# A change to a kernel

A Trainium2 kernel in raw Bass. Each change is traced through the code before it is run; then its result is given, and at the end why.

## The inputs

From the reference program:

~~~python
kernel_name = 'mk_xattn_ffn_d4_seqx_r8_1b00a1'
~~~

The reference program's inputs, by name, type and shape:

~~~text
x: float32 [32, 56, 128]
ctx_1024: float32 [32, 1500, 128]
mask_BxS2_ik0: int32 [32, 1500]
mask_BxS2_bk0: bool [32, 1500]
L0_xattn_Wq: float32 [128, 128]
L0_xattn_bq: float32 [128]
L0_xattn_Wk: float32 [128, 128]
L0_xattn_bk: float32 [128]
L0_ffn_gate_w: float32 [8, 128]
L0_ffn_gate_b: float32 [8]
L0_ffn_w1: float32 [8, 512, 128]
L0_ffn_b1: float32 [8, 512]
L0_ffn_w2: float32 [8, 128, 512]
L0_ffn_b2: float32 [8, 128]
L1_xattn_Wq: float32 [128, 128]
L1_xattn_bq: float32 [128]
L1_xattn_Wk: float32 [128, 128]
L1_xattn_bk: float32 [128]
L1_xattn_Wv: float32 [128, 128]
L1_xattn_bv: float32 [128]
L1_xattn_Wo: float32 [128, 128]
L1_xattn_bo: float32 [128]
L1_ffn_gate_w: float32 [128, 8]
L1_ffn_gate_b: float32 [8]
L1_ffn_w1: float32 [8, 128, 512]
L1_ffn_b1: float32 [8, 512]
L1_ffn_w2: float32 [8, 512, 128]
L1_ffn_b2: float32 [8, 128]
L2_xattn_w_q: float32 [128, 128]
L2_xattn_w_k: float32 [128, 128]
L2_xattn_w_v: float32 [128, 128]
L2_xattn_w_o: float32 [128, 128]
L2_ffn_w1: float32 [128, 512]
L2_ffn_b1: float32 [512]
L2_ffn_w2: float32 [512, 128]
L2_ffn_b2: float32 [128]
L3_xattn_ln_x_w: float32 [128]
L3_xattn_ln_x_b: float32 [128]
L3_xattn_ln_l_w: float32 [128]
L3_xattn_ln_l_b: float32 [128]
L3_xattn_Wq: float32 [128, 512]
L3_xattn_Wkv: float32 [128, 1024]
L3_xattn_q_scale: float32 [64]
L3_xattn_k_scale: float32 [64]
L3_xattn_Wo: float32 [512, 128]
L3_xattn_ln_o_w: float32 [128]
L3_xattn_ln_o_b: float32 [128]
L3_ffn_gate_w: float32 [2, 128]
L3_ffn_w1: float32 [2, 128, 512]
L3_ffn_b1: float32 [2, 512]
L3_ffn_w2: float32 [2, 512, 128]
L3_ffn_b2: float32 [2, 128]
L3_ffn_sw1: float32 [128, 512]
L3_ffn_sb1: float32 [512]
L3_ffn_sw2: float32 [512, 128]
L3_ffn_sb2: float32 [128]
~~~

## The kernel

This version passes the check below. Parts that the changes do not touch are left out, as marked.

~~~python
from contextlib import ExitStack
import concourse.bass as bass
from concourse import mybir
F32 = mybir.dt.float32
F32R = mybir.dt.float32r
I32 = mybir.dt.int32
ALU = mybir.AluOpType
ACT = mybir.ActivationFunctionType
AX = mybir.AxisListType
B, SQ, D = 32, 56, 128
SK = 1500
KT = 12
KP = SK // KT
TOK = B * SQ
NCH = 4
CH = TOK // NCH
NKC = 3
KC = SK // NKC
E, HID = 8, 512
HT = HID // D
TT = TOK // D
H16, DK = 16, 8
NG, HG = 2, 8
GF = HG * DK
GC = HG * SQ
HQ = H16 * SQ
RW = 2 * SQ
RT = HQ // RW
H8, DH = 8, 64
HQ3 = H8 * SQ
LN_EPS, L2_EPS = 1e-5, 1e-12
MAGIC = 12582912.0
MASKED = -1e9
MASKED_PARTS = (-999817216.0, -182784.0)
NEVER = -1e30
class Shared:
    norms = scaled_steps = products = loads = 0
def bcast(ap, n, at):
    shape = list(ap.shape)
    return ap.unsqueeze(at).broadcast_to(shape[:at] + [n] + shape[at:])
def one_ahead(eng, first, step, last):
    first(0, 0, 0)
    step(0, 0, 0)
    step(1, 1, 0)
    with eng.Fori(1, B // 2 - 1) as j:
        step(j * 2, 0, j)
        step(j * 2 + 1, 1, j)
    step(B - 2, 0, B // 2 - 1)
    last(B - 1, 1, B // 2 - 1)
# ... lines 50 to 53 left out
def wait(eng, sem, value):
    if not isinstance(value, int) or value > 0:
        eng.wait_ge(sem, value)
def plain(eng, s):
    eng.wait_ge(s.x_loaded, 16)
def start_at_one(nc, sems):
    with nc.Block() as block:
        @block.sync
        def _(sp):
            for sem in sems:
                sp.sem_inc(sem, 1)
def clear(nc, sems):
    with nc.Block() as block:
        @block.gpsimd
        def _(pool):
            for sem in sems:
                pool.sem_clear(sem)
def batch_of(b):
    return bass.ds(b * SQ, SQ)
def setup(nc, s, a):
    zeroed, consts_made = s.zeroed, s.consts_made
    with nc.Block() as block:
        @block.sync
        def _(sp):
            sp.dma_start(s.x_T[:, :], a["x_T"]).then_inc(s.x_loaded, 16)
            sp.wait_ge(s.x_loaded, 16)
        @block.gpsimd
        def _(pool):
            nc.gpsimd.memset(s.ident[:, :], 0.0).then_inc(zeroed, 1)
            pool.wait_ge(zeroed, 1)
            nc.gpsimd.affine_select(out=s.ident[:, :], in_=s.ident[:, :], compare_op=ALU.not_equal, fill=1.0,
                                    base=0, pattern=[[-1, D]], channel_multiplier=1).then_inc(consts_made, 1)
        @block.vector
        def _(dve):
            nc.vector.memset(s.ones[:, :], 1.0).then_inc(consts_made, 1)
            nc.vector.memset(s.average[:, :], 1.0 / D).then_inc(consts_made, 1)
            nc.vector.memset(s.eps[:, :], LN_EPS).then_inc(consts_made, 1)
            nc.vector.memset(s.eps_squared[:, :], LN_EPS * LN_EPS).then_inc(consts_made, 1)
def layer_norm(nc, s, name, src, dst, weight=None, bias=None, add_to=None, on_sync=None, on_pool=None,
# ... lines 93 to 97 left out
    tiles = [list(range(4 * c, min(4 * c + 4, TT))) for c in range(NCH)]
    def cols(t, c):
# ... lines 100 to 104 left out
        block = ctx.enter_context(nc.Block())
# ... lines 106 to 109 left out
            def _(sp):
                on_sync(sp)
        if on_pool is not None:
            @block.gpsimd
            def _(pool):
                on_pool(pool)
# ... lines 116 to 168 left out
        def _(pe):
            n = 0
            for i, (dst, w, src, bias, scale) in enumerate(pairs):
                if i:
                    pe.wait_ge(s.product_taken, n0 + n)
                for c in range(NCH):
                    nc.tensor.matmul(s.ps[0:w.shape[1], n % 8, 0:CH], w, src[:, c * CH:(c + 1) * CH],
                                     start=True, stop=True).then_inc(s.product_made, 1)
                    n += 1
# ... lines 178 to 187 left out
def load(nc, s, pairs):
    s.loads += len(pairs)
    with nc.Block() as block:
        @block.sync
        def _(sp):
            for dst, src in pairs:
                sp.dma_start(dst, src).then_inc(s.loaded, 16)
            sp.wait_ge(s.loaded, 16 * s.loads)
def attention_one_head(nc, s, a, norm):
# ... lines 197 to 199 left out
    with ExitStack() as ctx:
        def sb(name, shape, dt=F32):
            return ctx.enter_context(nc.sbuf_tensor(f"a0_{name}", shape, dt))
        sems = []
        def sem(name):
            sems.append(ctx.enter_context(nc.semaphore(f"a0_{name}")))
            return sems[-1]
# ... lines 207 to 211 left out
        chunk_max, row_max, shift = sb("chunk_max", [D, NKC]), sb("row_max", [D, 1]), sb("shift", [D, 1])
# ... lines 213 to 216 left out
        weights_loaded, padded, q_made, q_taken, qk_made, qk_taken, qbk_made, qbk_taken = (
            sem(n) for n in ("weights_loaded", "padded", "q_made", "q_taken", "qk_made", "qk_taken", "qbk_made",
                             "qbk_taken"))
# ... lines 220 to 223 left out
        probs_turned, turned_taken, mixed, scaled, out_turned, added, stats_made = (
# ... lines 225 to 234 left out
            def _(sp):
                for dst, src in ((wq[:, :], "L0_WqT"), (wk[:, :], "L0_Wk"), (bias[:, 0:1], "L0_bq"),
                                 (bias[:, 1:2], "L0_bk")):
                    sp.dma_start(dst, a[src]).then_inc(weights_loaded, 16)
                for b in range(2):
                    load_T(sp, b)
            @block.gpsimd
            def _(pool):
                nc.gpsimd.memset(q_pad[:, :, :], 0.0).then_inc(padded, 1)
        norm()
        batches = ExitStack()
        block = batches.enter_context(nc.Block())
# ... lines 247 to 261 left out
        def _(pe):
# ... lines 263 to 301 left out
            def mix(j):
# ... lines 303 to 307 left out
                for t in range(KT):
                    if t % TG == 0:
                        pe.wait_ge(turned_taken, j * NKC + t // TG + 1)
                    for u in range(2):
                        mm = nc.tensor.matmul(s.ps[QP * u:QP * u + QP, 6, 0:D], probs_T[:, t, QP * u:QP * u + QP],
                                              ctx_N[(2 * j + u) % NB][:, t, :], start=(t == 0), stop=(t == KT - 1),
                                              skip_group_check=True)
# ... lines 315 to 350 left out
        def _(dve):
            dve.wait_ge(weights_loaded, 64)
            dve.wait_ge(padded, 1)
            for c in range(NCH):
                dve.wait_ge(q_made, c + 1)
                nc.vector.tensor_scalar(q_pad[:, 8 * c:8 * c + 8, 0:SQ],
                                        s.ps[:, c, 0:CH].rearrange("d (b q) -> d b q", q=SQ), bias[:, 0:1], 1.0 / 32,
                                        ALU.add, ALU.mult).then_inc(q_taken, 1)
            dve.wait_ge(qbk_made, 1)
            nc.vector.tensor_copy(qbk[:, :], s.ps[:, 0, 0:PAIRS]).then_inc(qbk_taken, 1)
            def shifts(j):
# ... lines 362 to 366 left out
                nc.vector.tensor_reduce(row_max[:, :], chunk_max[:, :], AX.X, ALU.max, negate=True).then_inc(maxed, 1)
# ... lines 368 to 374 left out
            def scale(j):
# ... lines 376 to 379 left out
                nc.vector.tensor_scalar(out[:, :], s.ps[:, 6, 0:D], inv[:, 0:1], None, ALU.mult).then_inc(scaled, 1)
            def invert(j):
                dve.wait_ge(probs_made, j * NKC + NKC)
                nc.vector.tensor_reduce(row_sum[:, :], chunk_sum[:, :], AX.X, ALU.add).then_inc(summed, 1)
# ... lines 384 to 386 left out
                nc.vector.reciprocal(inv[:, :], row_sum[:, :]).then_inc(inverted, 1)
            def add(j):
                dve.wait_ge(out_turned, j + 1)
                cols = s.x_T[:, j * 2 * SQ:(j + 1) * 2 * SQ].rearrange("d (u q) -> d u q", u=2)
                nc.vector.tensor_tensor(cols, cols, s.ps[:, 7, 0:D].rearrange("d (u q) -> d u q", u=2)[:, :, 0:SQ],
                                        ALU.add).then_inc(added, 1)
# ... lines 393 to 400 left out
                    take_stats(2 * j - 1)
                    scale(j - 1)
                if j < PAIRS:
                    invert(j)
                if j:
                    add(j - 1)
                if j < PAIRS:
                    take_stats(2 * j)
# ... lines 409 to 414 stand in the diff
        sems = []
# ... lines 416 to 476 stand in the diff
                def chain(ins):
# ... lines 478 to 499 stand in the diff
                    chain(nc.vector.scalar_tensor_tensor(logits[:, :, :], won[:, :, :], -1e38, logits[:, :, :],
# ... lines 501 to 587 stand in the diff
    GR, GC4 = HPG * DK, HPG * SQ
    KQ = 3 * GR
    SHIFT = KQ + (2 if masked else 0)
    KS = SHIFT + 2
    NQ, NKB, NPR, GT = 3, 3, 6, 3
    PAIRS, SINGLES = RT, RT // 2
    ROWS = PAIRS + SINGLES
    PIECES = 12
    before_scores = [("rows", 1, 0), ("rows", 1, 1)]
    step_items = [[("rows", 1, n)] for n in range(2, ROWS)] + [[], []]
    step_items[1].append(("values", 1, 0))
    step_items[3].append(("values", 1, 1))
# ... lines 600 to 602 left out
    def of_batch(b, items):
        return [(kind, b + ahead, n) for kind, ahead, n in items if 0 <= b + ahead < B]
    prologue = [("keys", 0, n) for n in range(2)] + [("values", 0, n) for n in range(2)]
# ... lines 606 to 613 left out
    place = {item: k for k, item in enumerate(scratch)}
    made = {item: k + 1 for k, item in enumerate(scratch)}
# ... lines 616 to 635 left out
    with ExitStack() as ctx:
        def sb(name, shape, dt=F32, on=ctx):
            return on.enter_context(nc.sbuf_tensor(f"{layer}a_{name}", shape, dt))
        sems = []
        def sem(name):
            sems.append(ctx.enter_context(nc.semaphore(f"{layer}a_{name}")))
            return sems[-1]
# ... lines 643 to 648 left out
        q_dram = nc.dram_tensor(f"{layer}_q", [3, D, TOK], F32, kind="Internal").ap()
        valid = s.xn
        if masked:
            neg_dram = nc.dram_tensor(f"{layer}_neg", [B, 2, SK], F32, kind="Internal").ap()
            valid_dram = nc.dram_tensor(f"{layer}_valid", [B, SK], F32, kind="Internal").ap()
# ... lines 654 to 670 left out
        ones_set, products, scratch_dve, scratch_act = (
            sem(n) for n in ("ones_set", "products", "scratch_dve", "scratch_act"))
# ... lines 673 to 679 left out
        weights_loaded, mask_loaded, quads_loaded, zeroed, cut, prep, q_product, q_made, q_split = (
            sem(n) for n in ("weights_loaded", "mask_loaded", "quads_loaded", "zeroed", "cut", "prep", "q_product",
                             "q_made", "q_split"))
# ... lines 683 to 686 left out
        def load_first(sp):
# ... lines 688 to 703 left out
        def set_first(pool):
# ... lines 705 to 711 left out
            nc.gpsimd.affine_select(out=head_mask[:, :], in_=head_mask[:, :], compare_op=ALU.is_ge, fill=0.0,
                                    base=0, pattern=[[-DK, H16]], channel_multiplier=1).then_inc(cut, 1)
            pool.wait_ge(cut, 1)
            nc.gpsimd.affine_select(out=head_mask[:, :], in_=head_mask[:, :], compare_op=ALU.is_ge, fill=0.0,
                                    base=DK - 1, pattern=[[DK, H16]], channel_multiplier=-1).then_inc(cut, 1)
# ... lines 717 to 725 left out
        norm(on_sync=load_first, on_pool=set_first, squares=heads_out[:, 3, :])
        batches = ExitStack()
        block = batches.enter_context(nc.Block())
        @block.sync
        def _(sp):
# ... lines 731 to 770 left out
            def store_terms(first, chunks):
                sp.wait_ge(q_split, first + chunks)
                cols = slice(first * CH, (first + chunks) * CH)
# ... lines 774 to 1101 left out
def output_projection(nc, s, name, heads_out, wo_quad, bv_quad, bias):
    with ExitStack() as ctx:
        biased, product_made, added = (ctx.enter_context(nc.semaphore(f"{name}_{n}"))
                                       for n in ("biased", "product_made", "added"))
        blocks = ExitStack()
        block = blocks.enter_context(nc.Block())
        @block.tensor
        def _(pe):
            for c in range(NCH):
                pe.wait_ge(biased, c + 1)
                for g in range(4):
                    mm = nc.tensor.matmul(s.ps[:, c, 0:CH], wo_quad[:, g, :], heads_out[:, g, c * CH:(c + 1) * CH],
                                          start=(g == 0), stop=(g == 3))
                mm.then_inc(product_made, 1)
        @block.gpsimd
        def _(pool):
            for c in range(NCH):
                cols = heads_out[:, :, c * CH:(c + 1) * CH]
                nc.gpsimd.tensor_tensor(cols, cols, bcast(bv_quad[:, :], CH, 2), ALU.add).then_inc(biased, 1)
        @block.vector
        def _(dve):
            for c in range(NCH):
                dve.wait_ge(product_made, c + 1)
                nc.vector.scalar_tensor_tensor(s.x_T[:, c * CH:(c + 1) * CH], s.ps[:, c, 0:CH], bias,
                                               s.x_T[:, c * CH:(c + 1) * CH], ALU.add, ALU.add).then_inc(added, 1)
# ... lines 1127 to 1130 left out
        def sb(name, shape, dt=F32):
            return ctx.enter_context(nc.sbuf_tensor(f"q2_{name}", shape, dt))
        def sem(name):
            return ctx.enter_context(nc.semaphore(f"q2_{name}"))
        w1, w2, b1, b2 = sb("w1", [D, HID]), sb("w2", [D, HT, D]), sb("b1", [D, HT]), sb("b2", [D, 1])
# ... lines 1136 to 1139 left out
        weights, ready, hidden_made, scaled, cut, ends, sloped, joined, out_made = (
            sem(n) for n in ("weights", "ready", "hidden_made", "scaled", "cut", "ends", "sloped", "joined", "out_made"))
# ... lines 1142 to 1147 left out
        norm(on_sync=load_weights)
        block = ctx.enter_context(nc.Block())
# ... lines 1150 to 1190 left out
        def _(pool):
            for c in range(NCH):
                y0_c, y1_c, rest = y0[c % 2], y1[c % 2], clamped[c % 2]
                pool.wait_ge(ends, c * 2 + 2)
                nc.gpsimd.tensor_tensor(y1_c[:, :, :], y1_c[:, :, :], y0_c[:, :, :], ALU.subtract).then_inc(sloped, 1)
                pool.wait_ge(sloped, c * 2 + 1)
                pool.wait_ge(cut, c * CUTS + 5)
                nc.gpsimd.tensor_tensor(y1_c[:, :, :], y1_c[:, :, :], rest[:, :, :], ALU.mult).then_inc(sloped, 1)
# ... lines 1199 to 1253 left out
        def sb(name, shape, dt=F32):
            return ctx.enter_context(nc.sbuf_tensor(f"r3_{name}", shape, dt))
        def sem(name):
            return ctx.enter_context(nc.semaphore(f"r3_{name}"))
        w1, w2, b1, b2 = sb("w1", [D, NE, HID]), sb("w2", [D, NE * HT, D]), sb("b1", [D, NE * HT]), sb("b2", [D, NE])
        gate, gates = sb("gate", [D, 2]), sb("gates", [D, 2, D])
        bias = sb("bias", [D, 1])
        second = sb("second", [D, CH])
        routed_x = sb("routed_x", [D, 2, CH])
        hidden = sb("hidden", [D, 4, CH])
# ... lines 1264 to 1267 left out
        ready, gates_made, second_taken, route, hidden_made, hidden_taken, out_made, out_taken = (
            sem(n) for n in ("ready", "gates_made", "second_taken", "route", "hidden_made", "hidden_taken",
                             "out_made", "out_taken"))
        start_at_one(nc, [route, second_taken, out_taken, hidden_taken, out_made, hidden_made])
        NT = NE * HT
        block = ctx.enter_context(nc.Block())
# ... lines 1274 to 1334 left out
def attention_latents(nc, s, a):
    with ExitStack() as ctx:
        def sb(name, shape, dt=F32):
            return ctx.enter_context(nc.sbuf_tensor(f"l3_{name}", shape, dt))
        def sem(name):
            return ctx.enter_context(nc.semaphore(f"l3_{name}"))
# ... lines 1341 to 1354 left out
        loaded, columns_loaded, weights_loaded, others_loaded = (
            sem(n) for n in ("loaded", "columns_loaded", "weights_loaded", "others_loaded"))
        bias_made, bias_taken, rounded, rests = sem("bias_made"), sem("bias_taken"), sem("rounded"), sem("rests")
# ... lines 1358 to 1404 left out
                def _(pool):
                    for n, (whole, hi, lo) in enumerate(((wk, wk_hi, wk_lo), (latents, lat_hi, lat_lo))):
                        pool.wait_ge(rounded, n + 1)
                        nc.gpsimd.tensor_tensor(lo[:, :], whole[:, :], hi[:, :].bitcast(F32), ALU.subtract)\
                            .then_inc(rests, 1)
# ... lines 1410 to 1535 left out
        T = KT + 1
        NG = KT // 4
        LEAD = 4
        loop_space = ExitStack()
        def space(name, shape, dt=F32):
            return loop_space.enter_context(nc.sbuf_tensor(f"l3_{name}", shape, dt))
# ... lines 1542 to 1547 left out
        norms = space("norms", [KP, T, H8])
# ... lines 1549 to 1551 left out
        S = [space(f"S{u}", [KP, T, HQ3]) for u in range(2)]
# ... lines 1553 to 1578 left out
        block = batches.enter_context(nc.Block())
        @block.sync
        def _(sp):
            for b in range(1, B):
                sp.wait_ge(z_made, b)
                load_rows(sp, b)
# ... lines 1585 to 1848 left out
        def _(dve):
# ... lines 1850 to 1866 left out
            def scale_scores(b, i):
# ... lines 1868 to 1875 left out
                if t < KT:
                    ins = nc.vector.scalar_tensor_tensor(*heads_of, neg_cols[:, b, t:t + 1], factors, ALU.add, ALU.mult)
                else:
                    ins = nc.vector.tensor_tensor(*heads_of, factors, ALU.mult)
# ... lines 1880 to 1931 left out
            nc.vector.memset(norms[:, :, :], 1.0).then_inc(init, 1)
            dve.wait_ge(init, 1)
            center_latents(0)
            for b in range(-1, B):
# ... lines 1936 to 1962 left out
                elif b >= 1:
# ... lines 1964 to 1970 left out
        layer_norm(nc, s, "l3o", latents, s.xn, affine[:, 4:5], affine[:, 5:6], add_to=s.x_T)
def build(nc, a, out_T):
    with ExitStack() as ctx:
        def sb(name, shape, dt=F32):
            return ctx.enter_context(nc.sbuf_tensor(name, shape, dt))
        def sem(name):
            return ctx.enter_context(nc.semaphore(name))
        s = Shared()
        s.ps = ctx.enter_context(nc.psum_tensor("ps", [D, 8, 512], F32))
        s.x_T, s.xn, s.ident, s.ones = sb("x_T", [D, TOK]), sb("xn", [D, TOK]), sb("ident", [D, D]), sb("ones", [D, D])
        s.average, s.eps, s.eps_squared = sb("average", [D, D]), sb("eps", [D, 1]), sb("eps_squared", [D, 1])
        s.ctx_stats = sb("ctx_stats", [KP, B, KT, 6])
        s.means_made, s.centred, s.squared, s.vars_made, s.std_made, s.inverted, s.spread_made, s.scaled = (
            sem(n) for n in ("means_made", "centred", "squared", "vars_made", "std_made", "inverted", "spread_made",
                             "scaled"))
        s.product_made, s.product_taken, s.loaded, s.x_loaded, s.zeroed, s.consts_made = (
            sem(n) for n in ("product_made", "product_taken", "loaded", "x_loaded", "zeroed", "consts_made"))
        stored = sem("stored")
        def normalized(phase, **beside):
            layer_norm(nc, s, f"norm{phase}", s.x_T, s.xn, **beside)
        def run(phase, stage, *args):
            normalized(phase)
# ... lines 1993 to 2001 stand in the diff
        run(7, routed)
        with nc.Block() as block:
            @block.sync
            def _(sp):
                sp.dma_start(out_T, s.x_T[:, :]).then_inc(stored, 16)
                sp.wait_ge(stored, 16)
def _layouts(i, np):
    def by_tile(m):
        m = m.reshape((B, KP, KT) + m.shape[2:])
        return np.ascontiguousarray(np.moveaxis(m, (2, 1), (-2, -1))).reshape((B,) + m.shape[3:] + (SK,))
    a = {"x_T": i["x"].reshape(TOK, D).T, "ctx_N": i["ctx_1024"], "ctx_T": by_tile(i["ctx_1024"]),
# ... lines 2013 to 2025 left out
    a["L0_w1"] = i["L0_ffn_w1"].transpose(2, 0, 1).reshape(D, E * HID)
    a["L0_w2"] = i["L0_ffn_w2"].reshape(E, D, HT, D).transpose(3, 0, 2, 1).reshape(D, E * HT * D)
    a["L1_w1"] = i["L1_ffn_w1"].transpose(1, 0, 2).reshape(D, E * HID)
    a["L1_w2"] = i["L1_ffn_w2"].reshape(E, HT, D, D).transpose(2, 0, 1, 3).reshape(D, E * HT * D)
    for n in ("L0", "L1"):
        a[f"{n}_gate_b"] = i[f"{n}_ffn_gate_b"][None, :]
# ... lines 2032 to 2067 left out
~~~

## The check

Each version is built for the chip and then run in the instruction-level simulator with its race detector on. The run must end, and the outputs must be finite and agree with the reference within bounds. A version can fail by a data race, a semaphore race, a deadlock, NaN or inf, wrong values, a read of memory that it has not written, or a refusal by the build. The simulator fills memory that was never written with NaN and refuses most reads of bytes that still belong to an earlier tile.

## Change 1, to the kernel above

~~~diff
--- before.py
+++ after.py
@@ -409,6 +409,12 @@
         batches.close()
         clear(nc, sems)
 def mixture(nc, s, a, layer, norm, top2):
+    WS = 2 * HID + HT
+    CHOICES = 2 if top2 else 1
+    NS = TT * CHOICES + E - 1
+    GROUP = 4
+    NG = (NS + GROUP - 1) // GROUP
+    LOADS = [range(n, min(n + 2 * GROUP, NS)) for n in range(0, NS, 2 * GROUP)]
     with ExitStack() as ctx:
         def sb(name, shape, dt=F32):
             return ctx.enter_context(nc.sbuf_tensor(f"{layer}f_{name}", shape, dt))
@@ -416,61 +422,200 @@
         def sem(name):
             sems.append(ctx.enter_context(nc.semaphore(f"{layer}f_{name}")))
             return sems[-1]
-        w1, w2 = sb("w1", [D, E * HID]), sb("w2", [D, E * HT * D])
-        moe_loaded = sem("moe_loaded")
+        w12 = sb("w12", [D, E * WS])
+        by_expert = w12[:, :].rearrange("p (e c) -> p e c", e=E)
+        gate_w, gate_b = sb("gate_w", [D, E]), sb("gate_b", [1, E])
+        b1, b2 = sb("b1", [D, E, HT]), sb("b2", [E, D])
+        b1_blocks = sb("b1_blocks", [D, E, HT, E])
+        expert_bias = sb("expert_bias", [E, D])
+        rank, earlier = sb("rank", [D, E]), sb("earlier", [D, D])
+        zero_row = sb("zero_row", [D, D])
+        logits, best, eq, won, second, sel, place = (sb(n, [D, TT, E]) for n in
+                                                     ("logits", "best", "eq", "won", "second", "sel", "place"))
+        row_max, row_rank = sb("row_max", [D, TT]), sb("row_rank", [D, TT])
+        sel_sum = sb("sel_sum", [D, E])
+        share, slot, row_of = (sb(n, [D, 2, TT], dt) for n, dt in (("share", F32), ("slot", F32), ("row_of", I32)))
+        tiles_of = sb("tiles_of", [E, D])
+        first, last, weights_at = (sb(n, [E, 1]) for n in ("first", "last", "weights_at"))
+        begun, owner = sb("begun", [E, NS]), sb("owner", [E, NS])
+        offset = sb("offset", [1, NS], I32)
+        x_rows = sb("x_rows", [D, TT, D])
+        slots, slots_T, y_rows = sb("slots", [D, NS, D]), sb("slots_T", [D, NS, D]), sb("y_rows", [D, NS, D])
+        weights = [sb(f"weights{n}", [D, WS]) for n in range(3)]
+        hidden = [sb(f"hidden{n}", [D, HT, D]) for n in range(2)]
+        back = [sb(f"back{c}", [D, TT, D]) for c in range(CHOICES)]
+        slots_dram = nc.dram_tensor(f"{layer}_slots", [NS * D, D], F32, kind="Internal").ap()
+        y_dram = nc.dram_tensor(f"{layer}_y", [NS * D, D], F32, kind="Internal").ap()
+        gate_loaded, weights_loaded, const_made, emptied = (
+            sem(n) for n in ("gate_loaded", "weights_loaded", "const_made", "emptied"))
+        def load_first(sp):
+            sp.dma_start(gate_w[:, :], a[f"{layer}_gate_w"]).then_inc(gate_loaded, 16)
+            sp.dma_start(gate_b[:, :], a[f"{layer}_gate_b"]).then_inc(gate_loaded, 16)
+            sp.wait_ge(const_made, 2)
+            sp.dma_start(slots_dram.rearrange("(k p) d -> p k d", p=D), bcast(zero_row[:, :], NS, 1)).then_inc(emptied, 16)
+            sp.dma_start(b1[:, :, :].rearrange("p e j -> p (e j)"), a[f"{layer}_b1"]).then_inc(gate_loaded, 16)
+            sp.dma_start(b2[:, :], a[f"{layer}_b2"]).then_inc(gate_loaded, 16)
+            sp.dma_start(by_expert[:, :, 0:HID], a[f"{layer}_w1"].rearrange("p (e c) -> p e c", e=E))\
+                .then_inc(weights_loaded, 16)
+            sp.dma_start(by_expert[:, :, HID:2 * HID], a[f"{layer}_w2"].rearrange("p (e c) -> p e c", e=E))\
+                .then_inc(weights_loaded, 16)
+        def set_first(pool):
+            nc.gpsimd.memset(zero_row[:, :], 0.0).then_inc(const_made, 1)
+            nc.gpsimd.memset(earlier[:, :], 1.0).then_inc(const_made, 1)
+            pool.wait_ge(const_made, 2)
+            nc.gpsimd.affine_select(out=earlier[:, :], in_=earlier[:, :], compare_op=ALU.is_ge, fill=0.0, base=-1,
+                                    pattern=[[1, D]], channel_multiplier=-1).then_inc(const_made, 1)
+            nc.gpsimd.memset(b1_blocks[:, :, :, :], 0.0).then_inc(const_made, 1)
+            for e in range(E):
+                nc.gpsimd.memset(rank[:, e:e + 1], float(E - e)).then_inc(const_made, 1)
+        norm(on_sync=load_first, on_pool=set_first)
+        (logits_made, rows_turned, x_rows_made, bias_blocks, bias_made, exps_made, step, chosen, ranked, counted, rounded,
+         based, owned, offsets_made, offset_ready, rows_ready, scattered, slots_loaded, slots_turned, slots_T_made,
+         weights_taken, hidden_made, hidden_taken, tile_done, y_taken, y_stored, gathered, weighed, back_turned, added) = (
+            sem(n) for n in (
+                "logits_made", "rows_turned", "x_rows_made", "bias_blocks", "bias_made", "exps_made", "step", "chosen",
+                "ranked", "counted", "rounded", "based", "owned", "offsets_made", "offset_ready", "rows_ready", "scattered",
+                "slots_loaded", "slots_turned", "slots_T_made", "weights_taken", "hidden_made", "hidden_taken", "tile_done",
+                "y_taken", "y_stored", "gathered", "weighed", "back_turned", "added"))
+        def in_group(g):
+            return min(GROUP, NS - g * GROUP)
+        def tokens(c):
+            return min(GROUP, TT - c * GROUP)
         with nc.Block() as block:
             @block.sync
             def _(sp):
-                sp.dma_start(w1[:, :], a[f"{layer}_w1"]).then_inc(moe_loaded, 16)
-                sp.dma_start(w2[:, :], a[f"{layer}_w2"]).then_inc(moe_loaded, 16)
-        norm()
-        gate_w, gate_b = sb("gate_w", [D, E]), sb("gate_b", [1, E])
-        b1, neg_b1, b2 = sb("b1", [D, E, HT]), sb("neg_b1", [D, E, HT]), sb("b2", [E, D])
-        b1_blocks = sb("b1_blocks", [D, E, HT, E])
-        rank = sb("rank", [D, E])
-        logits, best, eq, won, second, gates = (sb(n, [D, TT, E]) for n in
-                                                ("logits", "best", "eq", "won", "second", "gates"))
-        row_max, row_rank = sb("row_max", [D, TT]), sb("row_rank", [D, TT])
-        weight_hi, weight_lo = sb("weight_hi", [E, TOK], F32R), sb("weight_lo", [E, TOK], F32R)
-        weight_T = sb("weight_T", [E, TOK])
-        pick = sb("pick", [E, E, D], F32R)
-        expert_bias = sb("expert_bias", [E, D])
-        spread = sb("spread", [D, 2, CH])
-        hidden = sb("hidden", [D, 4, CH])
-        load(nc, s, [(gate_w[:, :], a[f"{layer}_gate_w"]), (gate_b[:, :], a[f"{layer}_gate_b"]),
-                                  (b1[:, :, :].rearrange("p e j -> p (e j)"), a[f"{layer}_b1"]),
-                                  (b2[:, :], a[f"{layer}_b2"])])
-        logits_made, gates_ready, step, exps_made, bias_made, rank_made = (
-            sem(n) for n in ("logits_made", "gates_ready", "step", "exps_made", "bias_made", "rank_made"))
-        with nc.Block() as block:
+                sp.wait_ge(scattered, 16 * TT * CHOICES)
+                for n, tiles in enumerate(LOADS):
+                    sp.dma_start(slots[:, tiles[0]:tiles[-1] + 1, :],
+                                 slots_dram[tiles[0] * D:(tiles[-1] + 1) * D].rearrange("(k p) d -> p k d", p=D))\
+                        .then_inc(slots_loaded, 16)
+                    sp.wait_ge(slots_loaded, 16 * n + 16)
+                for tiles in LOADS:
+                    sp.wait_ge(y_taken, (tiles[-1] + GROUP) // GROUP)
+                    sp.dma_start(y_dram[tiles[0] * D:(tiles[-1] + 1) * D].rearrange("(k p) d -> p k d", p=D),
+                                 y_rows[:, tiles[0]:tiles[-1] + 1, :]).then_inc(y_stored, 16)
+            @block.gpsimd
+            def _(pool):
+                pool.wait_ge(emptied, 16)
+                pool.wait_ge(x_rows_made, NCH)
+                pool.wait_ge(rows_ready, CHOICES)
+                for t in range(TT):
+                    for c in range(CHOICES):
+                        nc.gpsimd.indirect_dma_start(slots_dram, bass.IndirectOffsetOnAxis(row_of[:, c, t:t + 1], 0),
+                                                     x_rows[:, t, :], None).then_inc(scattered, 16)
+                pool.wait_ge(y_stored, 16 * len(LOADS))
+                for t in range(TT):
+                    for c in range(CHOICES):
+                        nc.gpsimd.indirect_dma_start(back[c][:, t, :], None, y_dram,
+                                                     bass.IndirectOffsetOnAxis(row_of[:, c, t:t + 1], 0))\
+                            .then_inc(gathered, 16)
             @block.tensor
             def _(pe):
+                def first_product(k):
+                    g = k // GROUP
+                    if k % GROUP == 0:
+                        pe.wait_ge(slots_T_made, g + 1)
+                    if k >= 3:
+                        pe.wait_ge(hidden_taken, k - 2)
+                    pe.wait_ge(weights_taken, k + 1)
+                    for j in range(HT):
+                        mm = nc.tensor.matmul(s.ps[:, 2 + k % 3, j * D:(j + 1) * D], weights[k % 3][:, j * D:(j + 1) * D],
+                                              slots_T[:, k, :], start=True, stop=True, skip_group_check=True)
+                    mm.then_inc(hidden_made, 1)
+                def second_product(k):
+                    g = k // GROUP
+                    if k % GROUP == 0 and g >= 2:
+                        pe.wait_ge(y_taken, g - 1)
+                    out = s.ps[:, 5 + g % 2, k % GROUP * D:(k % GROUP + 1) * D]
+                    nc.tensor.matmul(out, owner[:, k:k + 1].broadcast_to([E, D]), expert_bias[:, :], start=True, stop=False,
+                                     skip_group_check=True)
+                    pe.wait_ge(hidden_taken, k + 1)
+                    for j in range(HT):
+                        mm = nc.tensor.matmul(out, hidden[k % 2][:, j, :], weights[k % 3][:, HID + j * D:HID + (j + 1) * D],
+                                              start=False, stop=(j == HT - 1), skip_group_check=True)
+                    mm.then_inc(tile_done, 1)
+                def turn_slots(g):
+                    pe.wait_ge(slots_loaded, 16 * (g // 2) + 16)
+                    if g >= 2:
+                        pe.wait_ge(slots_T_made, g - 1)
+                    for i in range(in_group(g)):
+                        mm = nc.tensor.transpose(s.ps[:, g % 2, i * D:(i + 1) * D], slots[:, g * GROUP + i, :], s.ident[:, :])
+                    mm.then_inc(slots_turned, 1)
+                pe.wait_ge(gate_loaded, 64)
                 for t in range(TT):
                     nc.tensor.matmul(s.ps[:, 7, t * E:(t + 1) * E], s.xn[:, t * D:(t + 1) * D], gate_w[:, :],
-                                     start=(t == 0), stop=False, skip_group_check=True)
+                                     start=True, stop=False, skip_group_check=True)
                     mm = nc.tensor.matmul(s.ps[:, 7, t * E:(t + 1) * E], s.ones[0:1, :], gate_b[:, :],
                                           start=False, stop=True, skip_group_check=True)
                 mm.then_inc(logits_made, 1)
-                pe.wait_ge(moe_loaded, 32)
-                pe.wait_ge(bias_made, 2)
+                for c in range(NCH):
+                    for i in range(tokens(c)):
+                        t = c * GROUP + i
+                        mm = nc.tensor.transpose(s.ps[:, c, i * D:(i + 1) * D], s.xn[:, t * D:(t + 1) * D], s.ident[:, :])
+                    mm.then_inc(rows_turned, 1)
+                pe.wait_ge(chosen, 1)
+                nc.tensor.matmul(s.ps[:, 4, 0:TT * E], earlier[:, :], sel[:, :, :].rearrange("p t e -> p (t e)"), start=True,
+                                 stop=False, skip_group_check=True)
+                for n in range(1, TT):
+                    mm = nc.tensor.matmul(s.ps[:, 4, n * E:TT * E], s.ones[:, :],
+                                          sel[:, 0:TT - n, :].rearrange("p t e -> p (t e)"), start=False,
+                                          stop=(n == TT - 1), skip_group_check=True)
+                mm.then_inc(ranked, 1)
+                pe.wait_ge(chosen, 2)
+                nc.tensor.matmul(s.ps[0:E, 5, 0:D], sel_sum[:, :], s.ones[:, :], start=True, stop=True).then_inc(counted, 1)
+                nc.tensor.matmul(s.ps[0:E, 5, D:D + NS], s.ones[:, 0:E], earlier[:, 0:NS], start=True, stop=True,
+                                 skip_group_check=True).then_inc(counted, 1)
+                pe.wait_ge(rounded, 2)
+                nc.tensor.matmul(s.ps[:, 7, 256:256 + E], tiles_of[:, :], earlier[0:E, 0:E], start=True, stop=True,
+                                 skip_group_check=True).then_inc(based, 1)
+                nc.tensor.matmul(s.ps[0:E, 7, 384:385], earlier[0:E, 0:E], tiles_of[:, 0:1], start=True, stop=True,
+                                 skip_group_check=True).then_inc(based, 1)
+                pe.wait_ge(owned, 1)
+                nc.tensor.matmul(s.ps[0:1, 7, 448:448 + NS], weights_at[:, :], owner[:, :], start=True, stop=True,
+                                 skip_group_check=True).then_inc(offsets_made, 1)
+                pe.wait_ge(weights_loaded, 32)
+                pe.wait_ge(bias_blocks, 1)
                 for n in range(E * HT):
-                    mm = nc.tensor.matmul(s.ps[0:E, 6, 0:D], b1_blocks[:, n // HT, n % HT, :],
-                                          w2[:, n * D:(n + 1) * D], start=(n == 0), stop=(n == E * HT - 1))
-                mm.then_inc(logits_made, 1)
-                pe.wait_ge(gates_ready, 1)
-                for t in range(TT):
-                    mm = nc.tensor.transpose(s.ps[0:E, t // 4, (t % 4) * D:(t % 4 + 1) * D], gates[:, t, :], s.ident[:, :])
-                mm.then_inc(logits_made, 1)
+                    e, j = n // HT, n % HT
+                    mm = nc.tensor.matmul(s.ps[0:E, 6, 0:D], b1_blocks[:, e, j, :],
+                                          w12[:, e * WS + HID + j * D:e * WS + HID + (j + 1) * D], start=(n == 0),
+                                          stop=(n == E * HT - 1))
+                mm.then_inc(bias_made, 1)
+                for g in range(2):
+                    turn_slots(g)
+                for k in range(NS + 1):
+                    if k < NS:
+                        first_product(k)
+                    if k:
+                        second_product(k - 1)
+                    if k % GROUP == 0 and k // GROUP + 2 < NG:
+                        turn_slots(k // GROUP + 2)
+                for c in range(NCH):
+                    for i in range(tokens(c)):
+                        t = c * GROUP + i
+                        if top2:
+                            pe.wait_ge(weighed, 2 * t + 2)
+                        elif i == 0:
+                            pe.wait_ge(gathered, 16 * TT)
+                        mm = nc.tensor.transpose(s.ps[:, c, i * D:(i + 1) * D], back[0][:, t, :], s.ident[:, :])
+                    mm.then_inc(back_turned, 1)
             @block.scalar
             def _(act):
+                for c in range(NCH):
+                    act.wait_ge(rows_turned, c + 1)
+                    nc.scalar.activation(x_rows[:, c * GROUP:c * GROUP + tokens(c), :].rearrange("p t d -> p (t d)"),
+                                         s.ps[:, c, 0:tokens(c) * D], ACT.Copy).then_inc(x_rows_made, 1)
                 if top2:
                     act.wait_ge(exps_made, 1)
                     nc.scalar.activation(best[:, :, :], best[:, :, :], ACT.Exp).then_inc(exps_made, 1)
-            @block.gpsimd
-            def _(pool):
-                nc.gpsimd.memset(b1_blocks[:, :, :, :], 0.0).then_inc(bias_made, 1)
-                for e in range(E):
-                    nc.gpsimd.memset(rank[:, e:e + 1], float(E - e)).then_inc(rank_made, 1)
+                act.wait_ge(weights_loaded, 32)
+                act.wait_ge(bias_blocks, 2)
+                act.wait_ge(offset_ready, 1)
+                for k in range(NS):
+                    at = act.value_load(offset[0:1, k:k + 1], min_val=0, max_val=(E - 1) * WS)
+                    if k >= 3:
+                        act.wait_ge(tile_done, k - 2)
+                    nc.scalar.activation(weights[k % 3][:, :], w12[:, bass.ds(at, WS)], ACT.Copy).then_inc(weights_taken, 1)
             @block.vector
             def _(dve):
                 count = [0]
@@ -478,22 +623,20 @@
                     count[0] += 1
                     ins.then_inc(step, 1)
                     dve.wait_ge(step, count[0])
-                dve.wait_ge(bias_made, 1)
-                for e in range(E):
-                    ins = nc.vector.tensor_copy(b1_blocks[:, e, :, e], b1[:, e, :])
-                ins.then_inc(bias_made, 1)
-                chain(nc.vector.tensor_scalar(neg_b1[:, :, :], b1[:, :, :], -1.0, None, ALU.mult))
-                chain(nc.vector.tensor_copy(pick[:, :, :], bcast(s.ident[0:E, 0:E], D, 2)))
-                dve.wait_ge(rank_made, E)
-                dve.wait_ge(logits_made, 1)
-                chain(nc.vector.tensor_copy(logits[:, :, :].rearrange("p t e -> p (t e)"), s.ps[:, 7, 0:TT * E]))
-                def choose(values, chosen):
+                def choose(values, picked):
                     chain(nc.vector.tensor_reduce(row_max[:, :], values[:, :, :], AX.X, ALU.max))
                     chain(nc.vector.tensor_tensor(eq[:, :, :], values[:, :, :], bcast(row_max[:, :], E, 2), ALU.is_equal))
                     chain(nc.vector.tensor_tensor(eq[:, :, :], eq[:, :, :], bcast(rank[:, :], TT, 1), ALU.mult))
                     chain(nc.vector.tensor_reduce(row_rank[:, :], eq[:, :, :], AX.X, ALU.max))
-                    chain(nc.vector.tensor_tensor(chosen[:, :, :], eq[:, :, :], bcast(row_rank[:, :], E, 2), ALU.is_equal))
+                    chain(nc.vector.tensor_tensor(picked[:, :, :], eq[:, :, :], bcast(row_rank[:, :], E, 2), ALU.is_equal))
+                dve.wait_ge(const_made, 4 + E)
+                chain(nc.vector.tensor_reduce(weights_at[:, :], earlier[0:E, 0:E], AX.X, ALU.add))
+                chain(nc.vector.tensor_scalar(weights_at[:, :], weights_at[:, :], -float(WS), float((E - 1) * WS), ALU.mult,
+                                              ALU.add))
+                dve.wait_ge(logits_made, 1)
+                chain(nc.vector.tensor_copy(logits[:, :, :].rearrange("p t e -> p (t e)"), s.ps[:, 7, 0:TT * E]))
                 choose(logits, won)
+                picks = won
                 if top2:
                     nc.vector.tensor_tensor(best[:, :, :], logits[:, :, :], bcast(row_max[:, :], E, 2), ALU.subtract)\
                         .then_inc(exps_made, 1)
@@ -501,87 +644,88 @@
                                                          ALU.mult, ALU.add))
                     dve.wait_ge(exps_made, 2)
                     choose(logits, second)
-                    chain(nc.vector.tensor_tensor(won[:, :, :], won[:, :, :], second[:, :, :], ALU.add))
-                    chain(nc.vector.tensor_tensor(won[:, :, :], won[:, :, :], best[:, :, :], ALU.mult))
-                    chain(nc.vector.tensor_reduce(row_max[:, :], won[:, :, :], AX.X, ALU.add))
-                    chain(nc.vector.reciprocal(row_max[:, :], row_max[:, :]))
-                    chain(nc.vector.tensor_tensor(won[:, :, :], won[:, :, :], bcast(row_max[:, :], E, 2), ALU.mult))
-                nc.vector.tensor_copy(gates[:, :, :], won[:, :, :]).then_inc(gates_ready, 1)
-                dve.wait_ge(logits_made, 2)
+                    nc.vector.tensor_tensor(sel[:, :, :], won[:, :, :], second[:, :, :], ALU.add).then_inc(chosen, 1)
+                else:
+                    nc.vector.tensor_copy(sel[:, :, :], won[:, :, :]).then_inc(chosen, 1)
+                dve.wait_ge(chosen, 1)
+                nc.vector.tensor_reduce(sel_sum[:, :], sel[:, :, :].rearrange("p t e -> p e t"), AX.X, ALU.add)\
+                    .then_inc(chosen, 1)
+                if top2:
+                    chain(nc.vector.tensor_tensor(eq[:, :, :], second[:, :, :], best[:, :, :], ALU.mult))
+                    chain(nc.vector.tensor_reduce(share[:, 1, :], eq[:, :, :], AX.X, ALU.add))
+                    chain(nc.vector.tensor_scalar(share[:, 0, :], share[:, 1, :], 1.0, None, ALU.add))
+                    chain(nc.vector.reciprocal(share[:, 0, :], share[:, 0, :]))
+                    chain(nc.vector.tensor_tensor(share[:, 1, :], share[:, 1, :], share[:, 0, :], ALU.mult))
+                dve.wait_ge(counted, 1)
+                nc.vector.tensor_scalar(tiles_of[:, :], s.ps[0:E, 5, 0:D], 1.0 / D, (D - 1.0) / (2 * D), ALU.mult, ALU.add)\
+                    .then_inc(rounded, 1)
+                dve.wait_ge(rounded, 1)
+                nc.vector.tensor_scalar(tiles_of[:, :], tiles_of[:, :], MAGIC, MAGIC, ALU.add, ALU.subtract)\
+                    .then_inc(rounded, 1)
+                dve.wait_ge(ranked, 1)
+                dve.wait_ge(based, 1)
+                chain(nc.vector.tensor_copy(place[:, :, :].rearrange("p t e -> p (t e)"), s.ps[:, 4, 0:TT * E]))
+                chain(nc.vector.scalar_tensor_tensor(place[:, :, :], bcast(s.ps[:, 7, 256:256 + E], TT, 1), float(D),
+                                                     place[:, :, :], ALU.mult, ALU.add))
+                for c, picks in enumerate((won, second)[:CHOICES]):
+                    chain(nc.vector.tensor_tensor(eq[:, :, :], picks[:, :, :], place[:, :, :], ALU.mult))
+                    chain(nc.vector.tensor_reduce(slot[:, c, :], eq[:, :, :], AX.X, ALU.add))
+                    nc.vector.tensor_copy(row_of[:, c, :], slot[:, c, :]).then_inc(rows_ready, 1)
+                dve.wait_ge(based, 2)
+                chain(nc.vector.tensor_copy(first[:, :], s.ps[0:E, 7, 384:385]))
+                dve.wait_ge(rounded, 2)
+                chain(nc.vector.tensor_tensor(last[:, :], first[:, :], tiles_of[:, 0:1], ALU.add))
+                dve.wait_ge(counted, 2)
+                chain(nc.vector.tensor_scalar(begun[:, :], s.ps[0:E, 5, D:D + NS], first[:, 0:1], None, ALU.is_ge))
+                chain(nc.vector.tensor_scalar(owner[:, :], s.ps[0:E, 5, D:D + NS], last[:, 0:1], None, ALU.is_ge))
+                nc.vector.tensor_tensor(owner[:, :], begun[:, :], owner[:, :], ALU.subtract).then_inc(owned, 1)
+                dve.wait_ge(offsets_made, 1)
+                nc.vector.tensor_copy(offset[:, :], s.ps[0:1, 7, 448:448 + NS]).then_inc(offset_ready, 1)
+                for e in range(E):
+                    ins = nc.vector.tensor_copy(b1_blocks[:, e, :, e], b1[:, e, :])
+                ins.then_inc(bias_blocks, 1)
+                nc.vector.tensor_scalar(by_expert[:, :, 2 * HID:WS], b1[:, :, :], -1.0, None, ALU.mult).then_inc(bias_blocks, 1)
+                dve.wait_ge(bias_made, 1)
                 chain(nc.vector.tensor_tensor(expert_bias[:, :], s.ps[0:E, 6, 0:D], b2[:, :], ALU.add))
-                dve.wait_ge(logits_made, 3)
-                for k in range(4):
-                    n = min(4, TT - 4 * k) * D
-                    chain(nc.vector.tensor_copy(weight_T[:, 4 * k * D:4 * k * D + n], s.ps[0:E, k, 0:n]))
-                chain(nc.vector.tensor_copy(weight_hi[:, :], weight_T[:, :]))
-                chain(nc.vector.tensor_tensor(weight_lo[:, :], weight_T[:, :], weight_hi[:, :].bitcast(F32), ALU.subtract))
-        hidden_made, hidden_taken, out_made, out_taken, spread_made, spread_taken = (
-            sem(n) for n in ("hidden_made", "hidden_taken", "out_made", "out_taken", "spread_made", "spread_taken"))
-        start_at_one(nc, [spread_taken, hidden_taken, out_taken, out_made])
-        NT = E * HT
-        with nc.Block() as block:
-            @block.tensor
-            def _(pe):
-                with pe.Fori(0, NCH) as c:
-                    def spread_weights(e):
-                        mm = nc.tensor.matmul(s.ps[:, 5 + e % 2, 0:CH], pick[:, e, :], weight_hi[:, bass.ds(c * CH, CH)],
-                                              start=True, stop=not top2)
-                        if top2:
-                            mm = nc.tensor.matmul(s.ps[:, 5 + e % 2, 0:CH], pick[:, e, :],
-                                                  weight_lo[:, bass.ds(c * CH, CH)], start=False, stop=True)
-                        mm.then_inc(spread_made, 1)
-                    def first_product(n):
-                        if n % HT == 0:
-                            pe.wait_ge(spread_taken, 1 + c * E + max(n // HT - 1, 0))
-                        if n >= 4:
-                            pe.wait_ge(hidden_taken, 1 + c * NT + n - 3)
-                        else:
-                            pe.wait_ge(hidden_taken, 1 + c * NT)
-                        nc.tensor.matmul(s.ps[:, n % 4, 0:CH], w1[:, n * D:(n + 1) * D],
-                                         s.xn[:, bass.ds(c * CH, CH)], start=True, stop=True).then_inc(hidden_made, 1)
-                    def second_product(n):
-                        pe.wait_ge(hidden_taken, 1 + c * NT + n + 1)
-                        mm = nc.tensor.matmul(s.ps[:, 4, 0:CH], w2[:, n * D:(n + 1) * D], hidden[:, n % 4, :],
-                                              start=False, stop=(n == NT - 1))
-                        mm.then_inc(out_made, 1)
-                    pe.wait_ge(out_taken, 1 + c)
-                    nc.tensor.matmul(s.ps[:, 4, 0:CH], expert_bias[:, :], weight_T[:, bass.ds(c * CH, CH)],
-                                     start=True, stop=False)
-                    for n in range(NT + 2):
-                        if n < NT:
-                            first_product(n)
-                            if n % HT == 0:
-                                spread_weights(n // HT)
-                        if n >= 2:
-                            second_product(n - 2)
-            @block.scalar
-            def _(act):
-                with act.Fori(0, NCH) as c:
-                    for e in range(E):
-                        act.wait_ge(spread_made, c * E + e + 1)
-                        if e >= 2:
-                            act.wait_ge(hidden_taken, 1 + c * NT + (e - 1) * HT)
-                        else:
-                            act.wait_ge(hidden_taken, 1 + c * NT)
-                        nc.scalar.activation(spread[:, e % 2, :], s.ps[:, 5 + e % 2, 0:CH], ACT.Copy)\
-                            .then_inc(spread_taken, 1)
-            @block.vector
-            def _(dve):
-                with dve.Fori(0, NCH) as c:
-                    for n in range(NT):
-                        e = n // HT
-                        dve.wait_ge(hidden_made, c * NT + n + 1)
-                        dve.wait_ge(spread_taken, 1 + c * E + e + 1)
-                        if n >= 4:
-                            dve.wait_ge(out_made, 1 + c * NT + n - 3)
-                        else:
-                            dve.wait_ge(out_made, 1 + c * NT)
-                        nc.vector.scalar_tensor_tensor(hidden[:, n % 4, :], s.ps[:, n % 4, 0:CH],
-                                                       neg_b1[:, e, n % HT:n % HT + 1], spread[:, e % 2, :],
-                                                       ALU.max, ALU.mult).then_inc(hidden_taken, 1)
-                    dve.wait_ge(out_made, 1 + c * NT + NT)
-                    nc.vector.tensor_tensor(s.x_T[:, bass.ds(c * CH, CH)], s.x_T[:, bass.ds(c * CH, CH)],
-                                            s.ps[:, 4, 0:CH], ALU.add).then_inc(out_taken, 1)
+                def take_slots(g):
+                    dve.wait_ge(slots_turned, g + 1)
+                    nc.vector.tensor_copy(slots_T[:, g * GROUP:g * GROUP + in_group(g), :].rearrange("p k d -> p (k d)"),
+                                          s.ps[:, g % 2, 0:in_group(g) * D]).then_inc(slots_T_made, 1)
+                def take_hidden(k):
+                    dve.wait_ge(hidden_made, k + 1)
+                    if k >= 2:
+                        dve.wait_ge(tile_done, k - 1)
+                    nc.vector.tensor_tensor(hidden[k % 2][:, :, :],
+                                            s.ps[:, 2 + k % 3, :].rearrange("p (j q) -> p j q", j=HT),
+                                            bcast(weights[k % 3][:, 2 * HID:WS], D, 2), ALU.max).then_inc(hidden_taken, 1)
+                def take_y(g):
+                    dve.wait_ge(tile_done, g * GROUP + in_group(g))
+                    nc.vector.tensor_copy(y_rows[:, g * GROUP:g * GROUP + in_group(g), :].rearrange("p k d -> p (k d)"),
+                                          s.ps[:, 5 + g % 2, 0:in_group(g) * D]).then_inc(y_taken, 1)
+                for g in range(2):
+                    take_slots(g)
+                for k in range(NS + 2):
+                    if k < NS:
+                        take_hidden(k)
+                    if k % GROUP == 2 and k // GROUP + 2 < NG:
+                        take_slots(k // GROUP + 2)
+                    if k >= GROUP + 1 and (k - GROUP - 1) % GROUP == 0:
+                        take_y((k - GROUP - 1) // GROUP)
+                done = (NS + 1 - GROUP - 1) // GROUP + 1
+                for g in range(done, NG):
+                    take_y(g)
+                for t in range(TT if top2 else 0):
+                    if t == 0:
+                        dve.wait_ge(gathered, 32 * TT)
+                    nc.vector.tensor_scalar(back[0][:, t, :], back[0][:, t, :], share[:, 0, t:t + 1], None, ALU.mult)\
+                        .then_inc(weighed, 1)
+                    dve.wait_ge(weighed, 2 * t + 1)
+                    nc.vector.scalar_tensor_tensor(back[0][:, t, :], back[1][:, t, :], share[:, 1, t:t + 1], back[0][:, t, :],
+                                                   ALU.mult, ALU.add).then_inc(weighed, 1)
+                for c in range(NCH):
+                    cols = s.x_T[:, c * GROUP * D:(c * GROUP + tokens(c)) * D]
+                    dve.wait_ge(back_turned, c + 1)
+                    nc.vector.tensor_tensor(cols, cols, s.ps[:, c, 0:tokens(c) * D], ALU.add).then_inc(added, 1)
         clear(nc, sems)
 def attention_16_heads(nc, s, a, layer, masked, biased, norm):
     G, HPG = 4, 4
@@ -1993,9 +2137,9 @@
             stage(nc, s, a, *args)
         setup(nc, s, a)
         attention_one_head(nc, s, a, lambda: normalized(0))
-        mixture(nc, s, a, "L0", lambda: normalized(1), False)
+        mixture(nc, s, a, "L0", lambda **beside: normalized(1, **beside), False)
         attention_16_heads(nc, s, a, "L1", True, True, lambda **beside: normalized(2, **beside))
-        mixture(nc, s, a, "L1", lambda: normalized(3), True)
+        mixture(nc, s, a, "L1", lambda **beside: normalized(3, **beside), True)
         attention_16_heads(nc, s, a, "L2", False, False, lambda **beside: normalized(4, **beside))
         quantized(nc, s, a, lambda **beside: normalized(5, **beside))
         attention_latents(nc, s, a)
~~~

### Trace

1. The hunks, in order.
- Constants: WS = 1028, CHOICES 1 or 2, NS = 21 or 35, NG = 6 or 9, LOADS in runs of 8 tiles.
- Buffers: w12, x_rows, slots, slots_T, y_rows, three weights, two hidden, back, two DRAM tensors, and 34 semaphores.
- `load_first` and `set_first` run inside the norm.
- Sync: `slots` loads and `y_dram` stores. Pool: indirect scatter and gather.
- PE: logits (bank 7), row transposes (0-3), ranks (4), counts (5), bases and offsets (7), bias (6), then slot transposes (0, 1), first product (2-4), second product (5, 6), and back transposes (0-3).
- ACT: x_rows and weight copies at a loaded offset.
- DVE: routing arithmetic, `take_slots`, `take_hidden`, `take_y`, weighting, and the final add.
- `build`: the lambdas now pass `**beside`.

2. Space for top2. w12 takes 32896 bytes, three slot arrays 53760, weights 12336, hidden 4096, back 14336, x_rows 7168 and the small ones about 8 KB, so about 132.5 KB. The globals add about 25 KB. That is far below the roughly 208 KiB that the Trainium skill (SBUF) gives as usable; the norm's own buffers are left out.

3. Set-up counts. `const_made` goes 1, 2 (the pool waits for 2), then select 3, blocks 4, ranks 12, and DVE waits for 4 + E = 12. The zero fill on sync waits for 2. `gate_loaded` receives four DMAs and PE waits for 64. DVE reads b1 only after `logits_made`, which lies behind that wait. The pool's scatter waits for `emptied` 16, so the zero fill has landed.

4. Arithmetic. The select keeps `-1 - p + i >= 0`, so earlier[p,i] = 1 for p < i. Ranks sum earlier rows plus whole earlier tiles for n = 1..13. The tile count is (count + 63.5)/128 rounded: 0 gives 0, 1 gives 1, 128 gives 1, 129 gives 2. weights_at[e] = -(7-e)·1028 + 7·1028 = e·1028. The largest offset is 7196, and 7196 + 1028 = 8224 = E·WS, in bounds. Tiles in use are at most 14·CHOICES + 7 = NS. Top1 uses weight 1; top2 uses 1/(1+x) and x/(1+x), matching the old normalisation.

5. Bits in shared banks. Does `start=True` for each t in bank 7 lose a partial sum? It clears bits over the bank but leaves data, and group t is finished before t+1 starts. The first product's four columns and the second product's tiles close one at a time too. The rank chain starts over all 112 columns, then adds. No sum is lost.

6. Scatter and slots. The pool waits for `x_rows_made` 4 and `rows_ready` CHOICES; sync waits for 16·14·CHOICES. Each load is waited for singly. `turn_slots(0)` overwrites bank 0, last read by ACT; the chain x_rows_made, scattered, slots_loaded orders it. Bank 4, read by `place`, is ordered before `first_product(2)` through `rows_ready` and the same chain. Scatter rows are distinct for distinct picks.

7. Main loop, NS = 21. PE k = 0: slots_T_made 1, weights_taken 1, bank 2, then turn_slots(2) after slots_T_made 1. Does the k = 0 bias matmul read expert_bias early? DVE writes it before `take_slots(0)`, whose increment PE has awaited. At k = 8 bank 4 is reused after hidden_taken 6, which covers tile 5, its last user. hidden[0] for k = 8 waits for tile_done 7, tile 6. weights[2] waits for tile_done 6, tile 5. Second product k = 8 waits for y_taken 1, from DVE trip 5, which needed only tile_done 4. DVE takes slots groups 2..5 at k = 2, 6, 10, 14 and y groups 0..4 at k = 5..21; `done` = 5 leaves group 5, waiting for tile_done 21. For NS = 35, `done` = 8 and group 8 remains, waiting for 35. No cycle appears.

8. Stores and tail. y_taken waits are 2, 4, 6 for 21 tiles, and 2, 4, 6, 8, 9 for 35. The gather waits for every store. Top2 DVE waits for 32·14 = 448; PE waits for weighed 2t + 2, or gathered 224 in top1. Banks 0-3 have been taken by then.

9. Banks in the routing part. The lines are `nc.tensor.matmul(s.ps[0:E, 5, 0:D], sel_sum[:, :], s.ones[:, :], ...).then_inc(counted, 1)` and directly after it `nc.tensor.matmul(s.ps[0:E, 5, D:D + NS], ...).then_inc(counted, 1)`, with no wait between. DVE does `dve.wait_ge(counted, 1)` and then reads `s.ps[0:E, 5, 0:D]`. What orders that read against the second matmul? DVE's wait for counted 2 comes only later, before `begun`. PE's next wait, `rounded` 2, comes after its write. So PE may write bank 5, quadrant 0, while VectorE reads the same bank and quadrant. The Trainium skill (PSUM) says disjoint columns do not help: a TensorE write with a VectorE read in one bank × quadrant is a collision.

10. Is it alone? `based` repeats the pattern: DVE waits for based 1 and reads `s.ps[:, 7, 256:256 + E]`, while the second `based` matmul writes `s.ps[0:E, 7, 384:385]`. DVE's wait for based 2 comes after the read. The bank 4 copy in between makes overlap in time unlikely but orders nothing. In bank 5 of the top1 mixture DVE goes from the `sel_sum` reduce straight to the wait, so its read starts right as the second matmul runs.

11. Other semaphores: each rises from one engine or from an alternation enforced by waits (`exps_made`), and DMA counts are awaited either singly or in total. Names and lambdas fit; the norm's printed signature has `on_sync` and `on_pool`.

12. Weighing. Values, loop counts, space and DRAM order all close. The unordered pair in bank 5, met first in the L0 mixture, stays open, with its like in bank 7. If the detector judges PSUM by bytes alone, the disjoint columns would let the version through; judged by bank, it should be reported. The forecast is a PSUM bank conflict.

Verdict before the run: it fails with a data race (chance of passing: 46 in 100).

### Result

The version failed with a data race.

~~~text
PsumBankConflict: PSUM bank conflict (core 0): DVE READ(ps) and the earlier PE WRITE(ps) both use PSUM bank 5, partitions 0-31, and nothing orders them: the earlier instruction is PE instruction #834 and engine DVE is only synchronized with PE instructions through #833.
Prior Instruction I-2714 :  PE Matmult out=[dt.float32@ps_set+2688:[[4096, 8], [1, 21]]] in=[dt.float32@L0f_earlier_set:[[128, 128], [1, 21]], dt.float32@ones_set:[[128, 128], [1, 8]]] start_tensor_calc=True stop_tensor_calc=True tile_size=(128, 32) tile_position=(0, 0)  update:S[L0f_counted]++1
Current Instruction I-3411 : DVE TensorScalarPtr wait:S[L0f_counted]>=1 out=[dt.float32@L0f_tiles_of_set:[[128, 8], [1, 128]]] in=[dt.float32@ps_set+2560:[[4096, 8], [1, 128]], 0.0078125, 0.49609375] op0=AluOpType.mult reverse0=False op1=AluOpType.add reverse1=False apply_transpose=False is_tensor_scalar_addr=False is_scalar_tensor_tensor=False is_tensor_tensor_scan=False negate_second_output=False  update:S[L0f_rounded]++1
~~~

## Trying a fix

Step 9 already found this. PE #834 is its second `counted` matmul, at offset 2688 = bank 5, column 128; the DVE read at 2560 starts bank 5, and its wait for 1 reaches only #833. The read needs `counted` 2. Step 10's like pair in bank 7 needs `based` 2.

~~~diff
--- before.py
+++ after.py
@@ -657,5 +657,5 @@
                     chain(nc.vector.reciprocal(share[:, 0, :], share[:, 0, :]))
                     chain(nc.vector.tensor_tensor(share[:, 1, :], share[:, 1, :], share[:, 0, :], ALU.mult))
-                dve.wait_ge(counted, 1)
+                dve.wait_ge(counted, 2)
                 nc.vector.tensor_scalar(tiles_of[:, :], s.ps[0:E, 5, 0:D], 1.0 / D, (D - 1.0) / (2 * D), ALU.mult, ALU.add)\
                     .then_inc(rounded, 1)
@@ -664,5 +664,5 @@
                     .then_inc(rounded, 1)
                 dve.wait_ge(ranked, 1)
-                dve.wait_ge(based, 1)
+                dve.wait_ge(based, 2)
                 chain(nc.vector.tensor_copy(place[:, :, :].rearrange("p t e -> p (t e)"), s.ps[:, 4, 0:TT * E]))
                 chain(nc.vector.scalar_tensor_tensor(place[:, :, :], bcast(s.ps[:, 7, 256:256 + E], TT, 1), float(D),
~~~

Both reads now come after both matmuls of their pair. PE issues each second matmul without a further DVE wait between, so neither count can deadlock; the later waits for 2 become redundant. Later writes to banks 5 and 7 lie behind `owned`, which follows the reads. No space or count changes. The risk is a second fault behind the first, in the indirect DMAs or the loaded weight offsets, which no run has yet reached. Chance of passing: 71 in 100.

The patched version stopped with an error in the simulator.

~~~text
RuntimeError: Attempt to update semaphore #165 q2_sloped but it's being used by a software dma
~~~

### A second try, on top of the first

The bank conflict is gone; a fault that it hid now shows. The message says that #165, named `q2_sloped`, is still held by a software DMA. In `quantized` the Pool's subtract and multiply increment `sloped`. The change's only Pool-issued DMAs are the two `indirect_dma_start` lines, counted on `scattered` and `gathered`. `sem` enters both in the mixture's `ExitStack`, so their numbers are free again once it closes; #165 was likely one of them. `clear(nc, sems)` zeroes the count but evidently leaves the claim. A repair can keep those numbers from any later compute update, in both layers. Making them in `build`, one pair per layer, holds them to the end, and each starts from zero, so the waits keep their counts and need no clearing.

~~~diff
--- before.py
+++ after.py
@@ -471,11 +471,12 @@
         norm(on_sync=load_first, on_pool=set_first)
         (logits_made, rows_turned, x_rows_made, bias_blocks, bias_made, exps_made, step, chosen, ranked, counted, rounded,
-         based, owned, offsets_made, offset_ready, rows_ready, scattered, slots_loaded, slots_turned, slots_T_made,
-         weights_taken, hidden_made, hidden_taken, tile_done, y_taken, y_stored, gathered, weighed, back_turned, added) = (
+         based, owned, offsets_made, offset_ready, rows_ready, slots_loaded, slots_turned, slots_T_made,
+         weights_taken, hidden_made, hidden_taken, tile_done, y_taken, y_stored, weighed, back_turned, added) = (
             sem(n) for n in (
                 "logits_made", "rows_turned", "x_rows_made", "bias_blocks", "bias_made", "exps_made", "step", "chosen",
-                "ranked", "counted", "rounded", "based", "owned", "offsets_made", "offset_ready", "rows_ready", "scattered",
+                "ranked", "counted", "rounded", "based", "owned", "offsets_made", "offset_ready", "rows_ready",
                 "slots_loaded", "slots_turned", "slots_T_made", "weights_taken", "hidden_made", "hidden_taken", "tile_done",
-                "y_taken", "y_stored", "gathered", "weighed", "back_turned", "added"))
+                "y_taken", "y_stored", "weighed", "back_turned", "added"))
+        scattered, gathered = s.scattered[layer], s.gathered[layer]
         def in_group(g):
             return min(GROUP, NS - g * GROUP)
@@ -2131,4 +2132,6 @@
             sem(n) for n in ("product_made", "product_taken", "loaded", "x_loaded", "zeroed", "consts_made"))
         stored = sem("stored")
+        s.scattered = {layer: sem(f"{layer}f_scattered") for layer in ("L0", "L1")}
+        s.gathered = {layer: sem(f"{layer}f_gathered") for layer in ("L0", "L1")}
         def normalized(phase, **beside):
             layer_norm(nc, s, f"norm{phase}", s.x_T, s.xn, **beside)
~~~

The four semaphores that indirect DMAs increment now have numbers that no other stage can receive, so the Pool's update of `sloped` meets no claim. Each pair serves one layer, so 224 in L0 and 448 in L1 still mean every DMA. Four more numbers stay taken throughout, which is small against the 256 on the core, of which some are reserved. The run reached `quantized` past both mixtures; what remains is the later stages, which the change leaves alone, and the comparison of values. Chance of passing: 80 in 100.

The patched version passed the check.

The run confirms both patches together; the patched version was not run on a chip. Waiting for `counted` 2 orders the bank 5 read, a cure; the `based` 2 wait was not tested alone. It gives up the overlap of those reads with the second matmuls and four reusable semaphore numbers. The second patch meets a rule of the simulator: the scatters and gathers were already awaited before the semaphores were released, so no late increment is shown.

## Why change 1 failed

The Trainium skill's PSUM page gives the first rule: TensorE writing and VectorE reading one bank and 32-partition quadrant at once collide, disjoint columns included. The earlier mixture was protected by its banks: after `logits_made` 1, PE went on to bank 6 while DVE read bank 7.

The second rule is inferred from the simulator's refusal and from the pass after the second patch: a semaphore number that a software DMA has used may stay claimed, so that a later compute update of it is refused, and `clear` did not lift the claim. Which semaphore of the mixtures had number 165 is not printed. The earlier mixture counted its loads on DMAs issued from sync, so releasing its semaphores met no such claim.

A chip can be harmed by the first fault: the same page gives PSUM_COLLISION, status 1004 and mostly wrong read data when the accesses overlap. Whether they overlap in time here was not run. For the second, no harm on a chip is shown.

The trace in hindsight. Step 9 decided the first fault, and the run bears it out. Step 12's doubt, "If the detector judges PSUM by bytes alone", is settled: the checker judges by bank and partitions. Its placing in the L0 mixture is confirmed too.

Step 10's like pair in bank 7 follows from the code, but no message reported it; the patched version waits for `based` 2 there.

No step foresaw the second fault. Step 11 looked at who raises each semaphore inside the mixture, not at who may receive its number after the `ExitStack` closes.

To carry over. When matmuls write different columns of one PSUM bank and quadrant, check that a reader on another engine is ordered against each of them, not merely the one for its own columns: the reader may wait for the later matmul, or the later matmul may wait for the read. When a change adds DMAs issued from the Pool, check also who may receive their semaphores' numbers afterwards.
